# A change to a kernel

A Trainium2 kernel in raw Bass. Each change is traced through the code before it is run; then its result is given, and at the end why.

## The inputs

From the reference program:

~~~python
kernel_name = 'mk_dlrm_tower_d1_rec_r8_06a54d'
~~~

The reference program's inputs, by name, type and shape:

~~~text
r_dense_t: float32 [2048, 256]
ids: int32 [2048, 26]
tbl_0: float32 [1000, 64]
tbl_1: float32 [12500, 64]
tbl_2: float32 [125000, 64]
tbl_3: float32 [12500, 64]
tbl_4: float32 [12500, 64]
tbl_5: float32 [1250, 64]
tbl_6: float32 [12500, 64]
tbl_7: float32 [12500, 64]
tbl_8: float32 [1250, 64]
tbl_9: float32 [1000, 64]
tbl_10: float32 [1250, 64]
tbl_11: float32 [1250, 64]
tbl_12: float32 [12500, 64]
tbl_13: float32 [125000, 64]
tbl_14: float32 [12500, 64]
tbl_15: float32 [125000, 64]
tbl_16: float32 [1000, 64]
tbl_17: float32 [1000, 64]
tbl_18: float32 [12500, 64]
tbl_19: float32 [1250, 64]
tbl_20: float32 [1000, 64]
tbl_21: float32 [1250, 64]
tbl_22: float32 [1250, 64]
tbl_23: float32 [1000, 64]
tbl_24: float32 [1000, 64]
tbl_25: float32 [1250, 64]
W_top1: float32 [768, 512]
b_top1: float32 [512]
W_top2: float32 [512, 256]
b_top2: float32 [256]
W_top3: float32 [256, 1]
L0_rec_Wd: float32 [128, 256]
L0_rec_gd: float32 [128]
L0_rec_bd: float32 [128]
L0_rec_Ws: float32 [128, 64]
L0_rec_gs: float32 [128]
L0_rec_bs: float32 [128]
L0_rec_Wsi: float32 [32, 26]
L0_rec_gsi: float32 [32]
L0_rec_bsi: float32 [32]
L0_rec_Wl: float32 [512, 528]
L0_rec_gl: float32 [512]
L0_rec_bl: float32 [512]
~~~

## The kernel

This version passes the check below. Parts that the changes do not touch are left out, as marked.

~~~python
import numpy as np
import concourse.bass as bass
from concourse import mybir
from contextlib import ExitStack
F32 = mybir.dt.float32
AFFINE = ((range(0, 3), range(3, 10)), (range(10, 13), range(13, 20)), (range(20, 23), range(23, 30)), (range(30, 32), ()))
BF16 = mybir.dt.bfloat16
I32 = mybir.dt.int32
ACT = mybir.ActivationFunctionType
ALU = mybir.AluOpType
AX = mybir.AxisListType.X
N_SAMPLES, N_TABLES, D_EMB = 2048, 26, 64
D_DENSE, D_OUT, N_PROJ = 256, 128, 32
D_PAIR, D_USED = 512, 384
D_H1, D_H2 = 512, 256
P = 128
TILE = P
TILES = N_SAMPLES // TILE
GRP = 4
GROUPS = TILE // GRP
ROWS = GRP * N_TABLES
CHUNKS = 4
CG = GROUPS // CHUNKS
CP = CG // 2
QG = 4
QC = N_PROJ // QG
EPS = 1e-5
PARTS = 9
LAST_LAG = 6
STEPS = TILES + LAST_LAG
class Step:
    def __init__(self, k, u):
        self.k, self.u, self.fixed = k, u, isinstance(k, int)
    def live(self, lag):
        return not self.fixed or 0 <= 2 * self.k + self.u - lag < TILES
    def tile(self, lag):
        return self.k * 2 + (self.u - lag)
    def slot(self, lag):
        return (self.u - lag) % 2
    def visits(self, lag):
        return self.k + (self.u - lag) // 2
    def count(self, lag, per, more):
        return self.k * (2 * per) + ((self.u - lag) * per + more)
def wait(eng, sem, value):
    if not isinstance(value, int) or value > 0:
        eng.wait_ge(sem, value)
def run_steps(eng, step):
    first = LAST_LAG + LAST_LAG % 2
    for s in range(first):
        step(Step(s // 2, s % 2))
    with eng.Fori(first // 2, TILES // 2) as k:
        step(Step(k, 0))
        step(Step(k, 1))
    for s in range(TILES, STEPS):
        step(Step(s // 2, s % 2))
def build(nc, d, y_out):
    with ExitStack() as ctx:
        def sb(name, shape, dt=F32):
            return ctx.enter_context(nc.sbuf_tensor(name, shape, dt))
        def sem(name):
            return ctx.enter_context(nc.semaphore(name))
        def bank(name):
            return ctx.enter_context(nc.psum_tensor(name, [P, 512], F32))
        ident = sb("ident", [P, P])
# ... lines 65 to 90 left out
        wd = sb("wd", [P, 2, D_OUT])
# ... lines 92 to 94 left out
        w2 = sb("w2", [P, 4, D_H2])
        w3 = sb("w3", [P, 2])
        cols = sb("cols", [P, 14])
        b1, b2 = cols[:, 0:4], cols[:, 4:6]
        gl, bl = cols[:, 6:9], cols[:, 9:12]
        gd, bd = cols[:, 12:13], cols[:, 13:14]
        gsi_b = sb("gsi_b", [P, N_PROJ])
        bsi_b = sb("bsi_b", [P, N_PROJ])
        eps = sb("eps", [P, 1])
# ... lines 104 to 119 left out
        yn = [sb(f"yn{i}", [P, TILE, N_PROJ]) for i in range(2)]
        feat = [sb(f"feat{i}", [P, TILE, 1 + N_PROJ]) for i in range(2)]
        zc = [sb(f"zc{i}", [P, QG, GROUPS, QC]) for i in range(2)]
        zs = [sb(f"zs{i}", [P, GRP, GROUPS, QC]) for i in range(2)]
        dense_x = [sb(f"dense_x{i}", [P, 2, TILE]) for i in range(2)]
        dense_h = [sb(f"dense_h{i}", [P, 2, TILE]) for i in range(2)]
        x_raw = sb("x_raw", [P, D_OUT])
        x_junk = sb("x_junk", [P, D_OUT])
        x_stat = sb("x_stat", [P, 3])
        x_n = sb("x_n", [P, D_OUT])
        o_junk = sb("o_junk", [P, D_PAIR])
        o_stat = sb("o_stat", [P, 3])
        o_n = sb("o_n", [P, D_USED])
        h0 = sb("h0", [P, 3, TILE])
        h1 = sb("h1", [P, 4, TILE])
        h2 = sb("h2", [P, 2, TILE])
        y_all = sb("y_all", [P, TILES])
        pa, pw, pv = bank("pa"), bank("pw"), bank("pv")
        pt = [bank("pt0"), bank("pt1")]
        pz, po, ph = bank("pz"), bank("po"), bank("ph")
        early_loaded, late_loaded, ids_loaded = sem("early_loaded"), sem("late_loaded"), sem("ids_loaded")
        gathered = [[sem(f"gathered{i}_{c}") for c in range(CHUNKS)] for i in range(2)]
        dense_x_loaded = [sem(f"dense_x_loaded{i}") for i in range(2)]
# ... lines 143 to 145 left out
        rows_ready, idx_ready, chunk_open = sem("rows_ready"), sem("idx_ready"), sem("chunk_open")
        prep_pe, prep_dve = sem("prep_pe"), sem("prep_dve")
        emb_t_done, w_done, v_done, t_done = sem("emb_t_done"), sem("w_done"), sem("v_done"), sem("t_done")
        z_done, o_done, ot_done, x_done = sem("z_done"), sem("o_done"), sem("ot_done"), sem("x_done")
        h1_done, h2_done, xt_done, y_done = sem("h1_done"), sem("h2_done"), sem("xt_done"), sem("y_done")
        emb_t_ready, v_ready, sq_ready, affine_ready = sem("emb_t_ready"), sem("v_ready"), sem("sq_ready"), sem("affine_ready")
        q_sd_ready, y_sd_ready = sem("q_sd_ready"), sem("y_sd_ready")
        x_raw_ready, x_ss_ready, x_sd_ready, x_n_ready, x_ready = (
            sem("x_raw_ready"), sem("x_ss_ready"), sem("x_sd_ready"), sem("x_n_ready"), sem("x_ready"))
        o_ss_ready, o_sd_ready, o_n_ready = sem("o_ss_ready"), sem("o_sd_ready"), sem("o_n_ready")
        h0_ready, h1_ready, h2_ready, y_ready = sem("h0_ready"), sem("h1_ready"), sem("h2_ready"), sem("y_ready")
        prod_ready, q_ready, q_rstd_ready, emb_n_ready = sem("prod_ready"), sem("q_ready"), sem("q_rstd_ready"), sem("emb_n_ready")
        ss_ready, y_rstd_ready, yn_ready = sem("ss_ready"), sem("y_rstd_ready"), sem("yn_ready")
        zc_ready, x_rstd_ready, o_rstd_ready = sem("zc_ready"), sem("x_rstd_ready"), sem("o_rstd_ready")
        EARLY = 13
        LATE = 4
        N_PREP = 14
        block = ctx.enter_context(nc.Block())
        @block.sync
        def _(sp):
            sp.dma_start(ids[:], d["ids_t"][:, :]).then_inc(ids_loaded, 16)
            sp.dma_start(base[:], d["table_base"]).then_inc(ids_loaded, 16)
            for to, src in ((ident[:], d["ident"]), (centre[:], d["centre"]), (ws2[:, 0], d["Ws"]), (ws2[:, 1], d["Ws"]),
                            (gs_b[:], d["gs"].to_broadcast([P, D_OUT])), (wsi_raw[:], d["wsi_diag"]),
                            (wsi_mask[:], d["wsi_mask"]), (pick[:], d["pick"]),
                            (bs_b[:], d["bs"].to_broadcast([PARTS, D_OUT])), (cols[:], d["cols"]),
                            (gsi_b[:], d["gsi"].to_broadcast([P, N_PROJ])), (bsi_b[:], d["bsi"].to_broadcast([P, N_PROJ])),
                            (wd[:], d["wd_t"])):
                sp.dma_start(to, src).then_inc(early_loaded, 16)
            for to, src in ((wl[:], d["wl_sq"]), (w1[:], d["w1_k"]), (w2[:], d["w2_k"]), (w3[:], d["w3_k"])):
                sp.dma_start(to, src).then_inc(late_loaded, 16)
            def step(s):
                if s.live(1):
                    wait(sp, x_done, s.count(1, 1, -1))
                    sp.dma_start(dense_x[s.slot(1)][:], d["dense_t"][s.tile(1)]).then_inc(dense_x_loaded[s.slot(1)], 16)
                if s.live(4):
                    wait(sp, h1_done, s.count(4, 1, -1))
                    sp.dma_start(dense_h[s.slot(4)][:], d["dense_t"][s.tile(4)]).then_inc(dense_h_loaded[s.slot(4)], 16)
                if s.live(3):
                    wait(sp, zc_ready, s.count(3, 2, 2))
                    wait(sp, o_done, s.count(3, 1, -1))
                    for c in range(QG):
                        for j in range(GRP):
                            sp.dma_start(zs[s.slot(3)][32 * c:32 * c + 32, j], zc[s.slot(3)][32 * j:32 * j + 32, c]
                                         ).then_inc(zs_loaded[s.slot(3)], 16)
            run_steps(sp, step)
            sp.wait_ge(y_ready, TILES)
            sp.dma_start(y_out, y_all[:]).then_inc(out_stored, 16)
            sp.wait_ge(out_stored, 16)
        @block.gpsimd
        def _(pool):
            pool.wait_ge(ids_loaded, 32)
            nc.gpsimd.tensor_tensor(rows[:], ids[:], base[:].to_broadcast([ROWS, TILES * GROUPS]), ALU.add).then_inc(rows_ready, 1)
            pool.wait_ge(rows_ready, 1)
            def step(s):
                if not s.live(0):
                    return
                for c in range(CHUNKS):
                    wait(pool, gathered[s.slot(0)][c], s.visits(0) * (16 * CG))
                nc.gpsimd.tensor_copy(idx[s.slot(0)][:], rows[:, bass.ds(s.tile(0) * GROUPS, GROUPS)]).then_inc(idx_ready, 1)
                pool.wait_ge(idx_ready, s.count(0, 1, 1))
                for c in range(CHUNKS):
                    wait(pool, emb_n_ready, s.count(0, CHUNKS, c + 1 - 2 * CHUNKS))
                    pool.sem_inc(chunk_open)
                    for g in range(c * CG, (c + 1) * CG):
                        pool.indirect_dma_start(
                            emb[s.slot(0)][:, g], None, d["tables"],
                            bass.IndirectOffsetOnAxis(ap=idx[s.slot(0)][:, g:g + 1], axis=0),
                        ).then_inc(gathered[s.slot(0)][c], 16)
            run_steps(pool, step)
        @block.scalar
        def _(act):
            act.wait_ge(prep_dve, 1)
            def affine(s, projections):
                for p in projections if s.live(2) else ():
                    ins = nc.scalar.activation(feat[s.slot(2)][:, :, 1 + p], yn[s.slot(2)][:, :, p], ACT.Identity,
                                               bias=bsi_b[:, p:p + 1], scale=gsi_b[:, p:p + 1])
                    if p == N_PROJ - 1:
                        ins.then_inc(affine_ready, 1)
            def step(s):
                for c in range(CHUNKS):
                    if s.live(0):
                        wait(act, emb_t_done, s.count(0, CHUNKS, c + 1))
                        wait(act, w_done, s.count(0, CHUNKS, c + 1 - CHUNKS))
                        nc.scalar.copy(emb_t[:, c].rearrange("p a r -> p (a r)"), pa[:, 0:CP * ROWS]).then_inc(emb_t_ready, 1)
                    if s.live(1):
                        wait(act, v_done, s.count(1, CHUNKS, c + 1))
                        wait(act, t_done, s.count(1, 2 * CHUNKS, 2 * c + 2 - 2 * CHUNKS))
                        nc.scalar.copy(v[:, c], pv[:]).then_inc(v_ready, 1)
                    if s.live(1 if c == 0 else 0):
                        at, b = (1, CHUNKS - 1) if c == 0 else (0, c - 1)
                        wait(act, q_ready, s.count(at, CHUNKS, b + 1))
                        wait(act, q_rstd_ready, s.count(at, CHUNKS, b + 1 - CHUNKS))
                        nc.scalar.activation(q_sd[:, CG * b:CG * (b + 1)], q[:, CG * b:CG * (b + 1)], ACT.Sqrt, bias=eps[:ROWS]).then_inc(q_sd_ready, 1)
                    if s.live(2) and c == 0:
                        if s.fixed and s.tile(2) == 0:
                            act.wait_ge(early_loaded, 16 * EARLY)
                        wait(act, yn_ready, s.count(2, 2 * CHUNKS, 2 * CHUNKS))
                        wait(act, z_done, s.count(2, 2, -2))
                    affine(s, AFFINE[c][0])
                    if s.live(1):
                        for h in range(2):
                            n = 2 * c + h
                            wait(act, t_done, s.count(1, 2 * CHUNKS, n + 1))
                            wait(act, ss_ready, s.count(1, 2 * CHUNKS, n - 1))
                            nc.scalar.activation(sq[h][:].rearrange("p a b -> p (a b)"), pt[h][:], ACT.Square).then_inc(sq_ready, 1)
                    if s.live(2) and c == 2:
                        wait(act, x_rstd_ready, s.count(2, 1, 1))
                        wait(act, xt_done, s.count(2, 1, 0))
                        nc.scalar.activation(x_n[:], x_raw[:], ACT.Copy, scale=x_stat[:, 2:3]).then_inc(x_n_ready, 1)
                    affine(s, AFFINE[c][1])
                    if s.live(1):
                        wait(act, ss_ready, s.count(1, 2 * CHUNKS, 2 * c + 2))
                        wait(act, y_rstd_ready, s.count(1, CHUNKS, c + 1 - CHUNKS))
                        nc.scalar.activation(y_sd[:, c], ss[:, c], ACT.Sqrt, bias=eps[:], scale=1.0 / N_PROJ).then_inc(y_sd_ready, 1)
                    if c == 0:
                        if s.live(5):
                            wait(act, o_done, s.count(5, 1, 1))
                            wait(act, o_n_ready, s.count(5, 1, 0))
                            nc.scalar.activation(o_junk[:], po[:], ACT.Square, accum_out=o_stat[:, 0:1]).then_inc(o_ss_ready, 1)
                        if s.live(5):
                            wait(act, o_ss_ready, s.count(5, 1, 1))
                            nc.scalar.activation(o_stat[:, 1:2], o_stat[:, 0:1], ACT.Sqrt, bias=eps[:], scale=1.0 / D_PAIR).then_inc(o_sd_ready, 1)
                    if c == 1:
                        if s.live(2):
                            wait(act, x_raw_ready, s.count(2, 1, 1))
                            wait(act, x_rstd_ready, s.count(2, 1, 0))
                            nc.scalar.activation(x_junk[:], x_raw[:], ACT.Square, accum_out=x_stat[:, 0:1]).then_inc(x_ss_ready, 1)
                        if s.live(5):
                            wait(act, o_rstd_ready, s.count(5, 1, 1))
                            wait(act, ot_done, s.count(5, 1, 0))
                            nc.scalar.activation(o_n[:], po[:, 0:D_USED], ACT.Copy, scale=o_stat[:, 2:3]).then_inc(o_n_ready, 1)
                        if s.live(2):
                            wait(act, x_ss_ready, s.count(2, 1, 1))
                            nc.scalar.activation(x_stat[:, 1:2], x_stat[:, 0:1], ACT.Sqrt, bias=eps[:], scale=1.0 / D_OUT).then_inc(x_sd_ready, 1)
                    if c == 2:
                        if s.live(2):
                            wait(act, xt_done, s.count(2, 1, 1))
                        if s.live(5):
                            wait(act, ot_done, s.count(5, 1, 1))
                            for k in range(3):
                                last = nc.scalar.activation(h0[:, k], ph[:, P * k:P * (k + 1)], ACT.Identity,
                                                            bias=bl[:, k:k + 1], scale=gl[:, k:k + 1])
                            last.then_inc(h0_ready, 1)
                        if s.live(2):
                            nc.scalar.activation(feat[s.slot(2)][:].rearrange("p (g j) f -> p j g f", j=GRP)[:, :, :, 0],
                                                 ph[:, 384:512].rearrange("p (j g) -> p j g", j=GRP), ACT.Identity,
                                                 bias=bd, scale=gd).then_inc(x_ready, 1)
            run_steps(act, step)
        @block.vector
        def _(dve):
            links = [0]
            def link(ins):
                links[0] += 1
                ins.then_inc(prep_dve, 1)
                dve.wait_ge(prep_dve, links[0])
            nc.vector.memset(eps[:], EPS)
            nc.vector.memset(ones[:], 1.0)
# ... lines 304 to 324 left out
            for k in range(2):
                nc.vector.tensor_scalar(picked[:, k, 0], part_hi[:, k], pick[:, 3 * k:3 * k + 1], None, ALU.mult)
            dve.wait_ge(prep_dve, links[0])
            link(nc.vector.tensor_scalar(picked[:, 0, 2], part_lo[:, 0], pick[:, 2:3], None, ALU.mult))
            for k in range(2):
# ... lines 330 to 344 left out
            def step(s):
                for c in range(CHUNKS):
                    if s.live(1 if c == 0 else 0):
                        at, b = (1, CHUNKS - 1) if c == 0 else (0, c - 1)
                        g = slice(CG * b, CG * (b + 1))
                        wait(dve, q_sd_ready, s.count(at, CHUNKS, b + 1))
                        nc.vector.reciprocal(q_rstd[:, g], q_sd[:, g]).then_inc(q_rstd_ready, 1)
                        wait(dve, q_rstd_ready, s.count(at, CHUNKS, b + 1))
                        wait(dve, v_done, s.count(at, CHUNKS, b + 1 - CHUNKS))
                        nc.vector.tensor_tensor(emb_n[:, g], emb[s.slot(at)][:, g],
                                                q_rstd[:, g].unsqueeze(2).to_broadcast([ROWS, CG, D_EMB]),
                                                ALU.mult).then_inc(emb_n_ready, 1)
                    if s.live(3) and c % 2:
                        half = c // 2
                        wait(dve, z_done, s.count(3, 2, half + 1))
                        if half == 0:
                            wait(dve, zs_loaded[s.slot(3)], s.visits(3) * (16 * QG * GRP))
                        nc.vector.tensor_copy(zc[s.slot(3)][:, :, 16 * half:16 * (half + 1)],
                                              pz[:].rearrange("p (g c q) -> p c g q", c=QG, q=QC)).then_inc(zc_ready, 1)
                    if s.live(1):
                        for h in range(2):
                            wait(dve, sq_ready, s.count(1, 2 * CHUNKS, 2 * c + h + 1))
                            wait(dve, y_sd_ready, s.count(1, CHUNKS, c + 1 - CHUNKS))
                            nc.vector.reduce_sum(ss[:, c, h], sq[h][:], AX).then_inc(ss_ready, 1)
                    if s.live(0):
                        wait(dve, w_done, s.count(0, CHUNKS, c + 1))
                        nc.vector.tensor_tensor(prod[:], pw[0:ROWS].rearrange("p (a b) -> p a b", b=D_EMB),
                                                emb[s.slot(0)][:, CG * c:CG * (c + 1)], ALU.mult).then_inc(prod_ready, 1)
                    if s.live(1):
                        wait(dve, y_sd_ready, s.count(1, CHUNKS, c + 1))
                        nc.vector.reciprocal(y_rstd[:, c], y_sd[:, c]).then_inc(y_rstd_ready, 1)
                    if s.live(0):
                        wait(dve, prod_ready, s.count(0, CHUNKS, c + 1))
                        wait(dve, q_sd_ready, s.count(0, CHUNKS, c + 1 - CHUNKS))
                        nc.vector.reduce_sum(q[:, CG * c:CG * (c + 1)], prod[:], AX).then_inc(q_ready, 1)
                    if s.live(1):
# ... lines 381 to 383 left out
                        for h in range(2):
                            out = yn[s.slot(1)][:].rearrange("p (a h j) f -> p h a j f", h=2, j=GRP)[:, h, CP * c:CP * (c + 1)]
                            nc.vector.tensor_tensor(
                                out, pt[h][:].rearrange("p (a j f) -> p a j f", a=CP, j=GRP),
                                y_rstd[:, c, h].rearrange("p (a j) -> p a j", a=CP).unsqueeze(3).to_broadcast([P, CP, GRP, N_PROJ]),
                                ALU.mult).then_inc(yn_ready, 1)
                    if c == 0:
                        if s.live(2):
                            wait(dve, x_done, s.count(2, 1, 1))
                            if s.live(6):
                                wait(dve, h2_done, s.count(6, 1, 1))
                            wait(dve, x_n_ready, s.count(2, 1, 0))
                            nc.vector.tensor_copy(x_raw[:], ph[:, 384:512]).then_inc(x_raw_ready, 1)
                        if s.live(6):
                            wait(dve, h2_done, s.count(6, 1, 1))
                            for m in range(2):
                                last = nc.vector.tensor_scalar(h2[:, m], ph[:, P * m:P * (m + 1)], b2[:, m:m + 1], 0.0, ALU.add, ALU.max)
                            last.then_inc(h2_ready, 1)
                    if c == 1 and s.live(6):
                        wait(dve, y_done, s.count(6, 1, 1))
                        nc.vector.tensor_copy(y_all[:, bass.ds(s.tile(6), 1)], ph[:, 0:1]).then_inc(y_ready, 1)
                    if c == 3 and s.live(5):
                        wait(dve, h1_done, s.count(5, 1, 1))
                        for m in range(4):
                            last = nc.vector.tensor_scalar(h1[:, m], ph[:, P * m:P * (m + 1)], b1[:, m:m + 1], 0.0, ALU.add, ALU.max)
                        last.then_inc(h1_ready, 1)
                    if s.live(2) and c == 1:
                        wait(dve, x_sd_ready, s.count(2, 1, 1))
                        wait(dve, x_n_ready, s.count(2, 1, 0))
                        nc.vector.reciprocal(x_stat[:, 2:3], x_stat[:, 1:2]).then_inc(x_rstd_ready, 1)
                    if s.live(5) and c == 0:
                        wait(dve, o_sd_ready, s.count(5, 1, 1))
                        nc.vector.reciprocal(o_stat[:, 2:3], o_stat[:, 1:2]).then_inc(o_rstd_ready, 1)
            run_steps(dve, step)
        @block.tensor
        def _(pe):
            pe.wait_ge(early_loaded, 16 * EARLY)
            ws_flat = ws2[:].rearrange("p h d -> p (h d)")
            nc.tensor.matmul(pa[:, 0:P], centre[:], ws_flat, start=True, stop=True).then_inc(prep_pe, 1)
            nc.tensor.matmul(pw[:, 0:P], ws_flat, centre[:], start=True, stop=True).then_inc(prep_pe, 1)
            pe.wait_ge(prep_dve, 5)
            nc.tensor.matmul(pv[:, 0:D_EMB], wc2[:], wc2[:, 0:D_EMB], start=True, stop=True).then_inc(prep_pe, 1)
            nc.tensor.matmul(pz[0:PARTS, 0:P], ones[:], wsi[:], start=True, stop=True).then_inc(prep_pe, 1)
            def step(s):
                for c in range(CHUNKS):
                    if s.live(0):
                        pe.wait_ge(gathered[s.slot(0)][c], (s.visits(0) + 1) * (16 * CG))
                        wait(pe, emb_t_ready, s.count(0, CHUNKS, c))
                        if s.fixed and s.tile(0) == 0 and c == 0:
                            pe.wait_ge(prep_dve, N_PREP)
                        for a in range(CP):
                            g = CG * c + 2 * a
                            last = nc.tensor.transpose(pa[:, ROWS * a:ROWS * (a + 1)],
                                                       emb[s.slot(0)][:, g:g + 2].rearrange("p g d -> p (g d)"), ident[:ROWS, :ROWS])
                        last.then_inc(emb_t_done, 1)
                    if s.live(1):
                        wait(pe, emb_n_ready, s.count(1, CHUNKS, c + 1))
                        wait(pe, v_ready, s.count(1, CHUNKS, c))
                        for a in range(CP):
                            g = CG * c + 2 * a
                            last = nc.tensor.matmul(pv[:, P * a:P * (a + 1)], emb_n[:, g:g + 2].rearrange("p g d -> p (g d)"), wsi[:],
                                                    start=True, stop=True)
                        last.then_inc(v_done, 1)
                    if s.live(3):
                        if c == 0:
                            wait(pe, affine_ready, s.count(3, 1, 1))
                            wait(pe, x_ready, s.count(3, 1, 1))
                        if c % 2 == 0:
                            wait(pe, zc_ready, s.count(3, 2, c // 2))
                        for g in range(CG * c, CG * (c + 1)):
                            for j in range(GRP):
                                t = feat[s.slot(3)][:, GRP * g + j]
                                col = N_PROJ * (g % 16)
                                last = nc.tensor.matmul(pz[32 * j:32 * j + 32, col:col + N_PROJ], t[:, 1:1 + N_PROJ], t[:, 0:N_PROJ],
                                                        start=True, stop=True)
                        if c % 2:
                            last.then_inc(z_done, 1)
                    if s.live(1):
                        wait(pe, v_ready, s.count(1, CHUNKS, c + 1))
                        for h in range(2):
                            wait(pe, yn_ready, s.count(1, 2 * CHUNKS, 2 * c + h - 1))
                            hd = slice(D_EMB * h, D_EMB * (h + 1))
                            nc.tensor.matmul(pt[h][:], wg_t[hd, :], v[hd, c], start=True, stop=False)
                            nc.tensor.matmul(pt[h][:], bs_rows[:], s_rows[:].rearrange("r a b -> r (a b)"),
                                             start=False, stop=True).then_inc(t_done, 1)
                    if s.live(0):
                        wait(pe, emb_t_ready, s.count(0, CHUNKS, c + 1))
                        wait(pe, prod_ready, s.count(0, CHUNKS, c))
                        for a in range(CP):
                            last = nc.tensor.matmul(pw[0:ROWS, P * a:P * (a + 1)], emb_t[:, c, a], gram[:], start=True, stop=True)
                        last.then_inc(w_done, 1)
                    if s.live(4) and c >= 2:
                        if c == 2:
                            if s.fixed and s.tile(4) == 0:
                                pe.wait_ge(prep_dve, N_PREP + 3)
                            pe.wait_ge(zs_loaded[s.slot(4)], (s.visits(4) + 1) * (16 * QG * GRP))
                            wait(pe, o_n_ready, s.count(4, 1, 0))
                        for k in range(4 * (c - 2), 4 * (c - 2) + 4):
                            last = nc.tensor.matmul(po[:], zs[s.slot(4)][:].rearrange("p j g q -> p (j g) q")[:, :, k], wl[:, k],
                                                    start=(k == 0), stop=(k == QC - 1))
                        if c == 3:
                            last.then_inc(o_done, 1)
                    if c == 0:
                        if s.live(6):
                            wait(pe, h1_ready, s.count(6, 1, 1))
                            for m in range(2):
                                for k in range(4):
                                    last = nc.tensor.matmul(ph[:, P * m:P * (m + 1)], w2[:, k, P * m:P * (m + 1)], h1[:, k], start=(k == 0), stop=(k == 3))
                            last.then_inc(h2_done, 1)
                        if s.live(2):
                            if s.fixed and s.tile(2) == 0:
                                pe.wait_ge(prep_dve, N_PREP + 3)
                            pe.wait_ge(dense_x_loaded[s.slot(2)], (s.visits(2) + 1) * 16)
                            wait(pe, x_ready, s.count(2, 1, 0))
                            for k in range(2):
                                last = nc.tensor.matmul(ph[:, 384:512], dense_x[s.slot(2)][:, k], wd[:, k], start=(k == 0), stop=(k == 1))
                            last.then_inc(x_done, 1)
                    if c == 1 and s.live(6):
                        wait(pe, h2_ready, s.count(6, 1, 1))
                        wait(pe, x_raw_ready, s.count(2, 1, 1) if s.live(2) else 0)
                        for k in range(2):
                            last = nc.tensor.matmul(ph[:, 0:1], h2[:, k], w3[:, k:k + 1], start=(k == 0), stop=(k == 1))
                        last.then_inc(y_done, 1)
                    if c == 2:
                        wait(pe, y_ready, s.count(6, 1, 1) if s.live(6) else 0)
                        if s.live(5):
                            wait(pe, o_n_ready, s.count(5, 1, 1))
                            for k in range(3):
                                last = nc.tensor.transpose(ph[:, P * k:P * (k + 1)], o_n[:, P * k:P * (k + 1)], ident[:])
                            last.then_inc(ot_done, 1)
                        if s.live(2):
                            wait(pe, x_raw_ready, s.count(2, 1, 1))
                            wait(pe, x_n_ready, s.count(2, 1, 1))
                            nc.tensor.transpose(ph[:, 384:512], x_n[:], ident[:]).then_inc(xt_done, 1)
                    if c == 3 and s.live(5):
                        if s.fixed and s.tile(5) == 0:
                            pe.wait_ge(late_loaded, 16 * LATE)
                        wait(pe, h0_ready, s.count(5, 1, 1))
                        wait(pe, x_ready, s.count(2, 1, 1) if s.live(2) else 0)
                        pe.wait_ge(dense_h_loaded[s.slot(5)], (s.visits(5) + 1) * 16)
                        for m in range(4):
                            for k in range(5):
                                rhs = h0[:, k] if k < 3 else dense_h[s.slot(5)][:, k - 3]
                                last = nc.tensor.matmul(ph[:, P * m:P * (m + 1)], w1[:, k, P * m:P * (m + 1)], rhs, start=(k == 0), stop=(k == 4))
                        last.then_inc(h1_done, 1)
            run_steps(pe, step)
def constants():
    ident = np.eye(P, dtype=np.float32)
    centre = (np.eye(P) - 1.0 / P).astype(np.float32)
    mask = np.kron(np.eye(GRP), np.ones((N_TABLES, N_PROJ))).astype(np.float32)
    pick = np.zeros((PARTS, 6), np.float32)
    for r in range(PARTS):
        pick[r, r // 3] = 1.0
        pick[r, 3 + r % 3] = 1.0
    return ident, centre, mask, pick
def kernel(**inputs):
    import concourse.bacc as bacc
# ... lines 541 to 544 left out
    ident, centre, mask, pick = constants()
# ... lines 546 to 555 left out
    arrays = {
        "tables": np.concatenate(tables),
        "ids_t": a["ids"].reshape(TILES * GROUPS, ROWS).T,
        "table_base": np.tile(first, GRP)[:, None],
# ... lines 560 to 572 left out
    d = {k: nc.dram_tensor("in_" + k, v.shape, mybir.dt.from_np(v.dtype), kind="ExternalInput").ap() for k, v in arrays.items()}
    y = nc.dram_tensor("y", (P, TILES), F32, kind="ExternalOutput").ap()
# ... lines 575 to 578 left out
~~~

## The check

Each version is built for the chip and then run in the instruction-level simulator with its race detector on. The run must end, and the outputs must be finite and agree with the reference within bounds. A version can fail by a data race, a semaphore race, a deadlock, NaN or inf, wrong values, a read of memory that it has not written, or a refusal by the build. The simulator fills memory that was never written with NaN and refuses most reads of bytes that still belong to an earlier tile.

## Change 1, to the kernel above

~~~diff
--- before.py
+++ after.py
@@ -3,7 +3,8 @@
 from concourse import mybir
 from contextlib import ExitStack
 F32 = mybir.dt.float32
-AFFINE = ((range(0, 3), range(3, 10)), (range(10, 13), range(13, 20)), (range(20, 23), range(23, 30)), (range(30, 32), ()))
+AFFINE_ACT = ((range(0, 2), range(2, 4)), (range(4, 6), range(6, 10)), (range(10, 12), range(12, 16)), (range(16, 18), range(18, 20)))
+AFFINE_DVE = (range(20, 23), range(23, 26), range(26, 29), range(29, 32))
 BF16 = mybir.dt.bfloat16
 I32 = mybir.dt.int32
 ACT = mybir.ActivationFunctionType
@@ -26,7 +27,7 @@
 QC = N_PROJ // QG
 EPS = 1e-5
 PARTS = 9
-LAST_LAG = 6
+LAST_LAG = 5
 STEPS = TILES + LAST_LAG
 class Step:
     def __init__(self, k, u):
@@ -156,6 +157,7 @@
         h0_ready, h1_ready, h2_ready, y_ready = sem("h0_ready"), sem("h1_ready"), sem("h2_ready"), sem("y_ready")
         prod_ready, q_ready, q_rstd_ready, emb_n_ready = sem("prod_ready"), sem("q_ready"), sem("q_rstd_ready"), sem("emb_n_ready")
         ss_ready, y_rstd_ready, yn_ready = sem("ss_ready"), sem("y_rstd_ready"), sem("yn_ready")
+        affine_dve_ready = sem("affine_dve_ready")
         zc_ready, x_rstd_ready, o_rstd_ready = sem("zc_ready"), sem("x_rstd_ready"), sem("o_rstd_ready")
         EARLY = 13
         LATE = 4
@@ -220,7 +222,7 @@
                 for p in projections if s.live(2) else ():
                     ins = nc.scalar.activation(feat[s.slot(2)][:, :, 1 + p], yn[s.slot(2)][:, :, p], ACT.Identity,
                                                bias=bsi_b[:, p:p + 1], scale=gsi_b[:, p:p + 1])
-                    if p == N_PROJ - 1:
+                    if p == AFFINE_ACT[-1][-1][-1]:
                         ins.then_inc(affine_ready, 1)
             def step(s):
                 for c in range(CHUNKS):
@@ -237,56 +239,62 @@
                         wait(act, q_ready, s.count(at, CHUNKS, b + 1))
                         wait(act, q_rstd_ready, s.count(at, CHUNKS, b + 1 - CHUNKS))
                         nc.scalar.activation(q_sd[:, CG * b:CG * (b + 1)], q[:, CG * b:CG * (b + 1)], ACT.Sqrt, bias=eps[:ROWS]).then_inc(q_sd_ready, 1)
+                    if s.live(5) and c == 0:
+                        wait(act, o_done, s.count(5, 1, 1))
+                        wait(act, o_n_ready, s.count(5, 1, 0))
+                        nc.scalar.activation(o_junk[:], po[:], ACT.Square, accum_out=o_stat[:, 0:1]).then_inc(o_ss_ready, 1)
+                        wait(act, o_ss_ready, s.count(5, 1, 1))
+                        nc.scalar.activation(o_stat[:, 1:2], o_stat[:, 0:1], ACT.Sqrt, bias=eps[:], scale=1.0 / D_PAIR).then_inc(o_sd_ready, 1)
                     if s.live(2) and c == 0:
                         if s.fixed and s.tile(2) == 0:
                             act.wait_ge(early_loaded, 16 * EARLY)
                         wait(act, yn_ready, s.count(2, 2 * CHUNKS, 2 * CHUNKS))
                         wait(act, z_done, s.count(2, 2, -2))
-                    affine(s, AFFINE[c][0])
+                    affine(s, AFFINE_ACT[c][0])
                     if s.live(1):
                         for h in range(2):
                             n = 2 * c + h
                             wait(act, t_done, s.count(1, 2 * CHUNKS, n + 1))
                             wait(act, ss_ready, s.count(1, 2 * CHUNKS, n - 1))
                             nc.scalar.activation(sq[h][:].rearrange("p a b -> p (a b)"), pt[h][:], ACT.Square).then_inc(sq_ready, 1)
-                    if s.live(2) and c == 2:
-                        wait(act, x_rstd_ready, s.count(2, 1, 1))
-                        wait(act, xt_done, s.count(2, 1, 0))
-                        nc.scalar.activation(x_n[:], x_raw[:], ACT.Copy, scale=x_stat[:, 2:3]).then_inc(x_n_ready, 1)
-                    affine(s, AFFINE[c][1])
+                    if s.live(5) and c == 0:
+                        wait(act, o_rstd_ready, s.count(5, 1, 1))
+                        wait(act, ot_done, s.count(5, 1, 0))
+                        nc.scalar.activation(o_n[:], po[:, 0:D_USED], ACT.Copy, scale=o_stat[:, 2:3]).then_inc(o_n_ready, 1)
+                    affine(s, AFFINE_ACT[c][1])
                     if s.live(1):
                         wait(act, ss_ready, s.count(1, 2 * CHUNKS, 2 * c + 2))
                         wait(act, y_rstd_ready, s.count(1, CHUNKS, c + 1 - CHUNKS))
                         nc.scalar.activation(y_sd[:, c], ss[:, c], ACT.Sqrt, bias=eps[:], scale=1.0 / N_PROJ).then_inc(y_sd_ready, 1)
                     if c == 0:
-                        if s.live(5):
-                            wait(act, o_done, s.count(5, 1, 1))
-                            wait(act, o_n_ready, s.count(5, 1, 0))
-                            nc.scalar.activation(o_junk[:], po[:], ACT.Square, accum_out=o_stat[:, 0:1]).then_inc(o_ss_ready, 1)
-                        if s.live(5):
-                            wait(act, o_ss_ready, s.count(5, 1, 1))
-                            nc.scalar.activation(o_stat[:, 1:2], o_stat[:, 0:1], ACT.Sqrt, bias=eps[:], scale=1.0 / D_PAIR).then_inc(o_sd_ready, 1)
-                    if c == 1:
-                        if s.live(2):
-                            wait(act, x_raw_ready, s.count(2, 1, 1))
-                            wait(act, x_rstd_ready, s.count(2, 1, 0))
-                            nc.scalar.activation(x_junk[:], x_raw[:], ACT.Square, accum_out=x_stat[:, 0:1]).then_inc(x_ss_ready, 1)
-                        if s.live(5):
-                            wait(act, o_rstd_ready, s.count(5, 1, 1))
-                            wait(act, ot_done, s.count(5, 1, 0))
-                            nc.scalar.activation(o_n[:], po[:, 0:D_USED], ACT.Copy, scale=o_stat[:, 2:3]).then_inc(o_n_ready, 1)
-                        if s.live(2):
-                            wait(act, x_ss_ready, s.count(2, 1, 1))
-                            nc.scalar.activation(x_stat[:, 1:2], x_stat[:, 0:1], ACT.Sqrt, bias=eps[:], scale=1.0 / D_OUT).then_inc(x_sd_ready, 1)
-                    if c == 2:
-                        if s.live(2):
-                            wait(act, xt_done, s.count(2, 1, 1))
+                        if s.live(2):
+                            wait(act, x_done, s.count(2, 1, 1))
                         if s.live(5):
                             wait(act, ot_done, s.count(5, 1, 1))
                             for k in range(3):
                                 last = nc.scalar.activation(h0[:, k], ph[:, P * k:P * (k + 1)], ACT.Identity,
                                                             bias=bl[:, k:k + 1], scale=gl[:, k:k + 1])
                             last.then_inc(h0_ready, 1)
+                        if s.live(2):
+                            wait(act, x_n_ready, s.count(2, 1, 0))
+                            nc.scalar.copy(x_raw[:], ph[:, 384:512]).then_inc(x_raw_ready, 1)
+                            wait(act, x_raw_ready, s.count(2, 1, 1))
+                            wait(act, x_rstd_ready, s.count(2, 1, 0))
+                            nc.scalar.activation(x_junk[:], x_raw[:], ACT.Square, accum_out=x_stat[:, 0:1]).then_inc(x_ss_ready, 1)
+                            wait(act, x_ss_ready, s.count(2, 1, 1))
+                            nc.scalar.activation(x_stat[:, 1:2], x_stat[:, 0:1], ACT.Sqrt, bias=eps[:], scale=1.0 / D_OUT).then_inc(x_sd_ready, 1)
+                    if c == 1 and s.live(2):
+                        wait(act, x_rstd_ready, s.count(2, 1, 1))
+                        wait(act, xt_done, s.count(2, 1, 0))
+                        nc.scalar.activation(x_n[:], x_raw[:], ACT.Copy, scale=x_stat[:, 2:3]).then_inc(x_n_ready, 1)
+                    if c == 2:
+                        if s.live(2):
+                            wait(act, xt_done, s.count(2, 1, 1))
+                        if s.live(5):
+                            wait(act, h2_done, s.count(5, 1, 1))
+                            for m in range(2):
+                                last = nc.scalar.activation(h2[:, m], ph[:, P * m:P * (m + 1)], ACT.Relu, bias=b2[:, m:m + 1])
+                            last.then_inc(h2_ready, 1)
                         if s.live(2):
                             nc.scalar.activation(feat[s.slot(2)][:].rearrange("p (g j) f -> p j g f", j=GRP)[:, :, :, 0],
                                                  ph[:, 384:512].rearrange("p (j g) -> p j g", j=GRP), ACT.Identity,
@@ -361,11 +369,17 @@
                             wait(dve, zs_loaded[s.slot(3)], s.visits(3) * (16 * QG * GRP))
                         nc.vector.tensor_copy(zc[s.slot(3)][:, :, 16 * half:16 * (half + 1)],
                                               pz[:].rearrange("p (g c q) -> p c g q", c=QG, q=QC)).then_inc(zc_ready, 1)
+                    if s.live(5) and c == 0:
+                        wait(dve, o_sd_ready, s.count(5, 1, 1))
+                        nc.vector.reciprocal(o_stat[:, 2:3], o_stat[:, 1:2]).then_inc(o_rstd_ready, 1)
                     if s.live(1):
                         for h in range(2):
                             wait(dve, sq_ready, s.count(1, 2 * CHUNKS, 2 * c + h + 1))
                             wait(dve, y_sd_ready, s.count(1, CHUNKS, c + 1 - CHUNKS))
                             nc.vector.reduce_sum(ss[:, c, h], sq[h][:], AX).then_inc(ss_ready, 1)
+                    if s.live(2) and c == 1:
+                        wait(dve, x_sd_ready, s.count(2, 1, 1))
+                        nc.vector.reciprocal(x_stat[:, 2:3], x_stat[:, 1:2]).then_inc(x_rstd_ready, 1)
                     if s.live(0):
                         wait(dve, w_done, s.count(0, CHUNKS, c + 1))
                         nc.vector.tensor_tensor(prod[:], pw[0:ROWS].rearrange("p (a b) -> p a b", b=D_EMB),
@@ -387,33 +401,22 @@
                                 out, pt[h][:].rearrange("p (a j f) -> p a j f", a=CP, j=GRP),
                                 y_rstd[:, c, h].rearrange("p (a j) -> p a j", a=CP).unsqueeze(3).to_broadcast([P, CP, GRP, N_PROJ]),
                                 ALU.mult).then_inc(yn_ready, 1)
-                    if c == 0:
-                        if s.live(2):
-                            wait(dve, x_done, s.count(2, 1, 1))
-                            if s.live(6):
-                                wait(dve, h2_done, s.count(6, 1, 1))
-                            wait(dve, x_n_ready, s.count(2, 1, 0))
-                            nc.vector.tensor_copy(x_raw[:], ph[:, 384:512]).then_inc(x_raw_ready, 1)
-                        if s.live(6):
-                            wait(dve, h2_done, s.count(6, 1, 1))
-                            for m in range(2):
-                                last = nc.vector.tensor_scalar(h2[:, m], ph[:, P * m:P * (m + 1)], b2[:, m:m + 1], 0.0, ALU.add, ALU.max)
-                            last.then_inc(h2_ready, 1)
-                    if c == 1 and s.live(6):
-                        wait(dve, y_done, s.count(6, 1, 1))
-                        nc.vector.tensor_copy(y_all[:, bass.ds(s.tile(6), 1)], ph[:, 0:1]).then_inc(y_ready, 1)
-                    if c == 3 and s.live(5):
+                    if s.live(2):
+                        if c == 0:
+                            wait(dve, z_done, s.count(2, 2, -2))
+                        for p in AFFINE_DVE[c]:
+                            last = nc.vector.tensor_scalar(feat[s.slot(2)][:, :, 1 + p], yn[s.slot(2)][:, :, p],
+                                                           gsi_b[:, p:p + 1], bsi_b[:, p:p + 1], ALU.mult, ALU.add)
+                        if c == CHUNKS - 1:
+                            last.then_inc(affine_dve_ready, 1)
+                    if c == 1 and s.live(5):
                         wait(dve, h1_done, s.count(5, 1, 1))
                         for m in range(4):
                             last = nc.vector.tensor_scalar(h1[:, m], ph[:, P * m:P * (m + 1)], b1[:, m:m + 1], 0.0, ALU.add, ALU.max)
                         last.then_inc(h1_ready, 1)
-                    if s.live(2) and c == 1:
-                        wait(dve, x_sd_ready, s.count(2, 1, 1))
-                        wait(dve, x_n_ready, s.count(2, 1, 0))
-                        nc.vector.reciprocal(x_stat[:, 2:3], x_stat[:, 1:2]).then_inc(x_rstd_ready, 1)
-                    if s.live(5) and c == 0:
-                        wait(dve, o_sd_ready, s.count(5, 1, 1))
-                        nc.vector.reciprocal(o_stat[:, 2:3], o_stat[:, 1:2]).then_inc(o_rstd_ready, 1)
+                    if c == 3 and s.live(5):
+                        wait(dve, y_done, s.count(5, 1, 1))
+                        nc.vector.tensor_copy(y_all[:, bass.ds(s.tile(5), 1)], ph[:, 0:1]).then_inc(y_ready, 1)
             run_steps(dve, step)
         @block.tensor
         def _(pe):
@@ -447,6 +450,7 @@
                     if s.live(3):
                         if c == 0:
                             wait(pe, affine_ready, s.count(3, 1, 1))
+                            wait(pe, affine_dve_ready, s.count(3, 1, 1))
                             wait(pe, x_ready, s.count(3, 1, 1))
                         if c % 2 == 0:
                             wait(pe, zc_ready, s.count(3, 2, c // 2))
@@ -485,47 +489,51 @@
                             last.then_inc(o_done, 1)
                     if c == 0:
                         if s.live(6):
-                            wait(pe, h1_ready, s.count(6, 1, 1))
-                            for m in range(2):
-                                for k in range(4):
-                                    last = nc.tensor.matmul(ph[:, P * m:P * (m + 1)], w2[:, k, P * m:P * (m + 1)], h1[:, k], start=(k == 0), stop=(k == 3))
-                            last.then_inc(h2_done, 1)
-                        if s.live(2):
-                            if s.fixed and s.tile(2) == 0:
-                                pe.wait_ge(prep_dve, N_PREP + 3)
-                            pe.wait_ge(dense_x_loaded[s.slot(2)], (s.visits(2) + 1) * 16)
-                            wait(pe, x_ready, s.count(2, 1, 0))
-                            for k in range(2):
-                                last = nc.tensor.matmul(ph[:, 384:512], dense_x[s.slot(2)][:, k], wd[:, k], start=(k == 0), stop=(k == 1))
-                            last.then_inc(x_done, 1)
-                    if c == 1 and s.live(6):
-                        wait(pe, h2_ready, s.count(6, 1, 1))
-                        wait(pe, x_raw_ready, s.count(2, 1, 1) if s.live(2) else 0)
-                        for k in range(2):
-                            last = nc.tensor.matmul(ph[:, 0:1], h2[:, k], w3[:, k:k + 1], start=(k == 0), stop=(k == 1))
-                        last.then_inc(y_done, 1)
-                    if c == 2:
-                        wait(pe, y_ready, s.count(6, 1, 1) if s.live(6) else 0)
+                            wait(pe, y_ready, s.count(6, 1, 1))
+                        if s.live(3):
+                            wait(pe, x_ready, s.count(3, 1, 1))
                         if s.live(5):
                             wait(pe, o_n_ready, s.count(5, 1, 1))
                             for k in range(3):
                                 last = nc.tensor.transpose(ph[:, P * k:P * (k + 1)], o_n[:, P * k:P * (k + 1)], ident[:])
                             last.then_inc(ot_done, 1)
                         if s.live(2):
-                            wait(pe, x_raw_ready, s.count(2, 1, 1))
-                            wait(pe, x_n_ready, s.count(2, 1, 1))
-                            nc.tensor.transpose(ph[:, 384:512], x_n[:], ident[:]).then_inc(xt_done, 1)
-                    if c == 3 and s.live(5):
+                            if s.fixed and s.tile(2) == 0:
+                                pe.wait_ge(prep_dve, N_PREP + 3)
+                            pe.wait_ge(dense_x_loaded[s.slot(2)], (s.visits(2) + 1) * 16)
+                            for k in range(2):
+                                last = nc.tensor.matmul(ph[:, 384:512], dense_x[s.slot(2)][:, k], wd[:, k], start=(k == 0), stop=(k == 1))
+                            last.then_inc(x_done, 1)
+                    if c == 1 and s.live(5):
                         if s.fixed and s.tile(5) == 0:
                             pe.wait_ge(late_loaded, 16 * LATE)
                         wait(pe, h0_ready, s.count(5, 1, 1))
-                        wait(pe, x_ready, s.count(2, 1, 1) if s.live(2) else 0)
+                        if s.live(2):
+                            wait(pe, x_raw_ready, s.count(2, 1, 1))
                         pe.wait_ge(dense_h_loaded[s.slot(5)], (s.visits(5) + 1) * 16)
                         for m in range(4):
                             for k in range(5):
                                 rhs = h0[:, k] if k < 3 else dense_h[s.slot(5)][:, k - 3]
                                 last = nc.tensor.matmul(ph[:, P * m:P * (m + 1)], w1[:, k, P * m:P * (m + 1)], rhs, start=(k == 0), stop=(k == 4))
                         last.then_inc(h1_done, 1)
+                    if c == 2:
+                        if s.live(5):
+                            wait(pe, h1_ready, s.count(5, 1, 1))
+                            for m in range(2):
+                                for k in range(4):
+                                    last = nc.tensor.matmul(ph[:, P * m:P * (m + 1)], w2[:, k, P * m:P * (m + 1)], h1[:, k], start=(k == 0), stop=(k == 3))
+                            last.then_inc(h2_done, 1)
+                        if s.live(2):
+                            wait(pe, x_raw_ready, s.count(2, 1, 1))
+                            wait(pe, x_n_ready, s.count(2, 1, 1))
+                            nc.tensor.transpose(ph[:, 384:512], x_n[:], ident[:]).then_inc(xt_done, 1)
+                    if c == 3 and s.live(5):
+                        wait(pe, h2_ready, s.count(5, 1, 1))
+                        if s.live(2):
+                            wait(pe, x_ready, s.count(2, 1, 1))
+                        for k in range(2):
+                            last = nc.tensor.matmul(ph[:, 0:1], h2[:, k], w3[:, k:k + 1], start=(k == 0), stop=(k == 1))
+                        last.then_inc(y_done, 1)
             run_steps(pe, step)
 def constants():
     ident = np.eye(P, dtype=np.float32)
~~~

### Trace

1. Hunks in order.
   - `AFFINE` splits into `AFFINE_ACT` (p 0–19) and `AFFINE_DVE` (p 20–31).
   - `LAST_LAG` goes from 6 to 5.
   - New semaphore `affine_dve_ready`. `affine_ready` now fires at p = `AFFINE_ACT[-1][-1][-1]`.
   - ACT: the `o_stat`/`o_n` chain moves into c=0. `x_raw` copy, `x_ss` and `x_sd` move to the end of c=0, `x_n` to c=1, and `h2` comes to ACT with Relu.
   - DVE: both reciprocals move earlier, `x_raw` and `h2` leave, affine p 20–31 arrives, `h1` moves to c=1, and `y_all` to c=3 at lag 5.
   - PE: the users of bank `ph` are reordered to `ot`, `x`, h1, h2, `xt`, y within one step.

2. Step counts. `first = 5 + 1 = 6`, so the prologue is s=0..5, the loop runs k=3..7 (s=6..15), and the tail is s=16..20. Lag 5 reaches tile 15 at s=20. The remaining `s.live(6)` on PE waits `y_ready` at s−5; at s=6 this is 1, and tile 0's y is copied at s=5, c=3. The counts agree.

3. Ranges. ACT covers 0–3, 4–9, 10–15, 16–19; DVE covers 20–22, 23–25, 26–28, 29–31. Together they give all 32 projections with no overlap. `range(18,20)[-1]` is 19, the last ACT one, so there is one increment per tile.

4. Could PE and a reader meet in bank `ph`? Take s=8.
   - PE c=0 waits `y_ready` 3 and `x_ready` 6, then writes `ot` and x.
   - ACT waits `x_done` before it reads `ph` for `h0`, so PE is finished with the bank there.
   - PE c=1 waits `h0_ready` and `x_raw_ready` before w1.
   - DVE reads after `h1_done`; PE c=2 waits `h1_ready`, then writes h2 and `xt`.
   - ACT waits `xt_done` and `h2_done`, then reads.
   - PE c=3 waits `h2_ready` and `x_ready`, and DVE waits `y_done`.
   Each handover is closed. In the tail without lag 2, ACT waits `ot_done` instead. Each start=True group finishes before the next on PE, so cleared bits hurt no open sum.

5. Reuse of small buffers.
   - `x_stat[:, 2:3]` lost its `x_n_ready` wait on DVE, but `x_sd_ready` follows ACT's `wait(act, x_n_ready, s.count(2, 1, 0))`.
   - `o_stat` is covered the same way by `o_n_ready`.
   - `h0`: ACT waited the previous `h2_done`, and those matmuls come after h1 on PE.
   - `h1`: DVE waited the previous `y_done`.
   - `h2`: PE's `y_ready` wait precedes the next `h2_done`.
   - `dense_h`: SP waits `h1_done` at s−5, covering the slot's previous tile s−6.

6. Is there a cycle of waits? ACT c=0 issues `o_sd` before the squares. DVE takes the o reciprocal before `ss`, and then `o_n` can run. PE's `ot` needs `o_n_ready` and its x needs `dense_x_loaded`; neither needs ACT's c=1. DVE c=1 waits `x_sd_ready`, which ACT gives at the end of c=0. PE's h1 needs `h0_ready`, also from the end of c=0. No cycle appears.

7. Legality. The DVE affine takes two fp32 pointer scalars of one dtype, with SBUF in and out. `gsi_b`, `bsi_b` and `b2` arrive under `early_loaded`, which PE waited before any `z_done` or `w_done` that DVE waits on. The ACT copy and Relu read PSUM, which is allowed.

8. `feat` slot reuse: DVE waits `z_done` count(2,2,−2) = 2(s−3), so tiles up to s−4 are finished; that is the slot's previous user. PE waits `affine_dve_ready` before it reads. This closes.

9. Who orders DVE's new read of `yn`? DVE itself wrote it one step earlier, with `.then_inc(yn_ready, 1)`. The new block has only `wait(dve, z_done, s.count(2, 2, -2))`; ACT, by contrast, waits `yn_ready`. The Trainium skill's VectorE page says that the pipeline drain does not make a same-engine read-after-write safe, and that the ordering mechanism is a semaphore (an intervening op also removed the measured staleness). The printed kernel waits on its own engine's semaphore for such pairs, as at `wait(dve, prod_ready, ...)` and `wait(dve, q_rstd_ready, ...)`.

10. Does another wait cover it indirectly? Middle trip, s=8: PE's t matmul for c=0, h=1 waits `yn_ready` at 8·7+0 = 56, which is all of tiles 0–6. Then `t_done` leads to ACT's square, and `sq_ready` 58 is waited by DVE in `reduce_sum` before the affine. So tile 6 is ordered while lag 1 is live. The same holds from s=2 through s=16.

11. Tail, s=17: lag 1 would be tile 16, so it is not live. Lag 2 is tile 15, slot 1, live. DVE c=0 skips the `q_rstd`, `ss`, `prod` and `yn` blocks. Before the affine it waits only `o_sd_ready` for tile 12 and `z_done` = 2·15−2 = 28.
   - `z_done` 28 is tile 13, issued by PE in step 16 at c=3, ahead of that chunk's t matmuls. It therefore precedes the last two `yn` writes.
   - `o_sd_ready` 13: ACT issues that Sqrt above its own `wait(act, yn_ready, ...)` in c=0, and it depends on `o_done` from step 16.

12. Could something after the writes in step 16 help? After its c=3 `yn` writes DVE waits `y_done` for tile 11. PE's y follows `h2_ready` and `x_ready`, both from ACT c=2. PE's last `yn_ready` wait in step 16 is 8·15+2·3+1−1 = 126, and 128 is needed. The left-out lines 381–383 stand before the `yn` write, so they cannot wait for it. Nothing that DVE waits on before step 17's first affine implies 127 or 128.

13. That affine reads `yn[1][:, :, 20]` over all 128 samples, including groups of c=3 written by those two instructions. Between them stand the three p=29–31 operations, the y copy and the o reciprocal. On silicon these make stale data unlikely, since the page reports that one intervening op removed it, but they are no semaphore order. Values would probably come out right; a race detector that works by semaphores sees an unordered write and read.

14. Weighing. The counts, `ph`, small-buffer reuse and the wait graph close. The one open pair is DVE's write of `yn` for tile 15 in step 16, c=3, against DVE's affine read in step 17, c=0. It is the same on every schedule, because no wait in the program covers it. The forecast is a data race on `yn1` in the tail; the remaining doubt is whether the detector accepts in-order DVE work with instructions between.

Verdict before the run: it fails with a data race (chance of passing: 21 in 100).

### Result

The version failed with a data race.

~~~text
RaceCondition: Single-core race (core 0)
READ(yn1) without proper synchronization with prior op WRITE(yn1) which is DVE instruction #905, but this READ is only synchronized with DVE instructions through #904.
Prior Instruction I-3249 : DVE TensorTensor wait:S[y_rstd_ready]>=64 out=[dt.float32@yn1_set+3072:[[4096, 128], [256, 4], [1, 128]]] in=[dt.float32@pt0_set:[[512, 128], [1, 512]], dt.float32@y_rstd_set+96:[[128, 128], [1, 16], [0, 32]]] op=AluOpType.mult  update:S[yn_ready]++1
Current Instruction I-3259 : DVE TensorScalarPtr wait:S[z_done]>=28 out=[dt.float32@feat1_set+21:[[4224, 128], [33, 128]]] in=[dt.float32@yn1_set+20:[[4096, 128], [32, 128]], dt.float32@gsi_b_set+20:[[32, 128], [1, 1]], dt.float32@bsi_b_set+20:[[32, 128], [1, 1]]] op0=AluOpType.mult reverse0=False op1=AluOpType.add reverse1=False apply_transpose=False is_tensor_scalar_addr=False is_scalar_tensor_tensor=False is_tensor_tensor_scan=False negate_second_output=False 
~~~

## Trying a fix

Steps 9 to 14 found this fault. I-3249, DVE #905, reads `pt0` and writes `yn1`, raising `yn_ready` to 127; I-3259 is the p=20 affine, waiting `z_done` 28 and ordered only through #904. The affine needs its own `yn_ready` wait.

~~~diff
--- before.py
+++ after.py
@@ -404,4 +404,5 @@
                     if s.live(2):
                         if c == 0:
+                            wait(dve, yn_ready, s.count(2, 2 * CHUNKS, 2 * CHUNKS))
                             wait(dve, z_done, s.count(2, 2, -2))
                         for p in AFFINE_DVE[c]:
~~~

At s=17 the new wait asks for 8·15 + 8 = 128, the full total of `yn_ready`, so both c=3 writes of tile 15 are ordered before the first affine read. DVE issued all counted writes one step earlier, so the wait cannot deadlock. Later overwrites of `yn` follow `affine_dve_ready`, PE, `t_done` and `sq_ready`. The main doubt is a second fault in the reordered `ph` chain that the first one hid. Chance of passing: 88 in 100.

The patched version passed the check.

The run confirms that the added `yn_ready` wait closes the reported race and that no second fault shows in the `ph` chain; the patched version was not run on a chip. The patch cures the fault by supplying the missing order. While lag 1 is live the wait repeats an order that `sq_ready` already gives, so it gives up no part of the change. No printed line shows another place to mend.

## Why change 1 failed

DVE program order alone does not order a read after a write: the rule comes from the message and the Trainium skill's VectorE page. Before the change the affine reads of `yn` were all on ACT, behind `wait(act, yn_ready, s.count(2, 2 * CHUNKS, 2 * CHUNKS))`.

On a chip the values would likely come out right (not run), since several DVE operations stand between the write and the read.

The trace in hindsight. The forecast of a data race on `yn1` in the tail was right, and steps 9 to 12 decided it. Their numbers hold when recounted: 56 and 58 at s=8, 28 and 13 at s=17, and 126 against 128 at the end of step 16. Step 12 ruled out the left-out lines by their position in step 16, where they stand before the write; in step 17 they are skipped with the `yn` block, as step 11 says.

The doubt in steps 13 and 14, whether the detector accepts in-order DVE work with instructions between, is settled: it does not. The h=1 write, which the message does not name, stands just as open, and the wait for 128 covers both. The `ph` handovers, buffer reuse and wait graph, closed in steps 4 to 6, are borne out in simulation by the patched version.

To carry over. To carry over: when work moves onto the engine that produces its input, check that a semaphore wait or an explicit drain still orders the read after the write, the wait either directly on the producer's semaphore or through a chain of other waits, and test the pipeline's tail steps, where waits of other stages that covered the read by chance are no longer issued.
